# A change to a kernel

A Trainium2 kernel in raw Bass. Each change is traced through the code before it is run; then its result is given, and at the end why.

## The inputs

The reference program's inputs, by name, type and shape:

~~~text
x: float32 [3125, 32]
src: int32 [50000]
dst: int32 [50000]
edge_attr_3: float32 [50000, 3]
L0_gnn_W_gat: float32 [32, 128]
L0_gnn_attn_l: float32 [4, 32]
L0_gnn_attn_r: float32 [4, 32]
L0_gnn_W_ih: float32 [96, 128]
L0_gnn_W_hh: float32 [96, 32]
L0_gnn_b_ih: float32 [96]
L0_gnn_b_hh: float32 [96]
L1_gnn_stn1_w: float32 [125, 1, 64]
L1_gnn_stn1_b: float32 [64]
L1_gnn_stn2_w: float32 [125, 64, 64]
L1_gnn_stn2_b: float32 [64]
L1_gnn_stn3_w: float32 [64, 64]
L1_gnn_stn3_b: float32 [64]
L1_gnn_stn4_w: float32 [64, 3]
L1_gnn_stn4_b: float32 [3]
L1_gnn_conv_w: float32 [125, 32, 32]
L1_gnn_conv_b: float32 [32]
~~~

## The kernel

This version passes the check below. Parts that the changes do not touch are left out, as marked.

~~~python
from contextlib import ExitStack
import concourse.bass as bass
from concourse import mybir
F32 = mybir.dt.float32
F16 = mybir.dt.float16
BF16 = mybir.dt.bfloat16
I32 = mybir.dt.int32
U32 = mybir.dt.uint32
ALU = mybir.AluOpType
ACT = mybir.ActivationFunctionType
AX_X = mybir.AxisListType.X
N, FEAT, HEADS = 3125, 32, 4
E = 50000
KS, DIM = 5, 3
K = KS ** DIM
HID = 64
NB, BPC = 6, 21
CN = NB * BPC
NC = -(-N // CN)
# ... lines 20 to 36 left out
assert FULL == EP - 1 and EP * ET > E and NC * BPC == LO * HI and NG % 2 == 0 and NGR * GB == BPC
# ... lines 38 to 40 left out
G3 = 3 * FEAT
HW = G3 + 1
NROW = FEAT + DIM + 1
# ... lines 44 to 47 left out
    def link(ins):
        count[0] += 1
        ins.then_inc(sem, 1)
        eng.wait_ge(sem, base + count[0])
    return link, count
def node_prep(nc, ctx, a, k, bank):
# ... lines 54 to 57 left out
    xm = k.gh[:, :, 0:FEAT]
    sq = k.gh[:, :, FEAT:2 * FEAT]
    stat = sb("stat", [CN, 4, NC])
# ... lines 61 to 65 left out
    wih = sb("wih", [G3, HEADS, FEAT])
    whh = sb("whh", [G3, FEAT])
    bhh = sb("bhh", [CN, G3])
    wgatT = sb("wgatT", [FEAT, HEADS, FEAT])
    wihT = sb("wihT", [FEAT, HEADS, G3])
    whhT = sb("whhT", [FEAT, G3])
# ... lines 72 to 88 left out
    NQ = -(-NC // 4)
    def on_sync(sp):
# ... lines 91 to 95 left out
        for i, name in enumerate(("L0_gnn_attn_l", "L0_gnn_attn_r")):
# ... lines 97 to 99 left out
        for tile, source in (
                (wih[:, :, :].rearrange("g h o -> g (h o)"), a["L0_gnn_W_ih"]), (whh[:, :], a["L0_gnn_W_hh"]),
                (k.bih[:, :], a["L0_gnn_b_ih"].rearrange("(o f) -> o f", o=1).to_broadcast([CN, G3])),
                (bhh[:, :], a["L0_gnn_b_hh"].rearrange("(o f) -> o f", o=1).to_broadcast([CN, G3]))):
            sp.dma_start(tile, source).then_inc(gru_in, 16)
    def on_gpsimd(pool):
# ... lines 106 to 108 left out
        nc.gpsimd.affine_select(out=k.wc[:, :, G3:HW], in_=k.wc[:, :, G3:HW], compare_op=ALU.not_equal, fill=1.0,
                                base=-FEAT, pattern=[[0, HEADS], [0, 1]], channel_multiplier=1).then_inc(wc_clear, 1)
    def on_scalar(act):
        act.wait_ge(var_set, 1)
        nc.scalar.activation(stat[:, 2, :], stat[:, 1, :], ACT.Sqrt).then_inc(sd_set, 1)
        act.wait_ge(weights_turned, 1)
        nc.scalar.copy(wihT[:, :, :].rearrange("o h g -> o (h g)"), bank[6][0:FEAT, 0:HEADS * G3]).then_inc(turned_out, 1)
        nc.scalar.copy(wgatT[:, :, :].rearrange("o h f -> o (h f)"), bank[7][0:FEAT, 0:HEADS * FEAT])\
            .then_inc(turned_out, 1)
        nc.scalar.copy(whhT[:, :], bank[7][0:FEAT, HEADS * FEAT:HEADS * FEAT + G3]).then_inc(turned_out, 1)
        act.wait_ge(wc_done, 1)
        act.wait_ge(wc_clear, 2)
        nc.scalar.copy(k.wc[0:FEAT, :, 0:G3], bank[3][0:FEAT, 0:HEADS * G3].rearrange("f (h g) -> f h g", h=HEADS))\
            .then_inc(wc_set, 1)
        def gates_out(q):
            n = min(4, NC - 4 * q)
            act.wait_ge(gh_done, q + 1)
            nc.scalar.copy(k.gh[:, 4 * q:4 * q + n, :].rearrange("n c g -> n (c g)"), bank[6 + q % 2][0:CN, 0:n * G3])\
                .then_inc(gh_set, 1)
        for q in range(NQ):
# ... lines 129 to 134 left out
            if q >= 1:
                gates_out(q - 1)
        gates_out(NQ - 1)
    def on_tensor(pe):
        pe.wait_ge(gru_in, 64)
        pe.wait_ge(w_in, 48)
        for h in range(HEADS):
            nc.tensor.transpose(bank[6][0:FEAT, h * G3:(h + 1) * G3], wih[:, h, :], k.ident[0:G3, 0:G3])
            nc.tensor.transpose(bank[7][0:FEAT, h * FEAT:(h + 1) * FEAT], wgat[:, h, :], k.ident[0:FEAT, 0:FEAT])
        nc.tensor.transpose(bank[7][0:FEAT, HEADS * FEAT:HEADS * FEAT + G3], whh[:, :], k.ident[0:G3, 0:G3])\
            .then_inc(weights_turned, 1)
        pe.wait_ge(turned_out, 3)
        for h in range(HEADS):
            last = nc.tensor.matmul(bank[3][0:FEAT, h * G3:(h + 1) * G3], wgatT[:, h, :], wihT[:, h, :],
# ... lines 149 to 151 left out
        def turn(q):
            for c in range(4 * q, min(4 * q + 4, NC)):
                last = nc.tensor.transpose(bank[q % 2][0:FEAT, (c - 4 * q) * CN:(c - 4 * q + 1) * CN],
                                           k.tab_a[:, c, 0:FEAT], k.ident[0:CN, 0:CN])
            last.then_inc(h_turned, 1)
        turn(0)
        for q in range(NQ):
            if q + 1 < NQ:
# ... lines 160 to 163 left out
            for c in range(4 * q, min(4 * q + 4, NC)):
                nc.tensor.matmul(bank[2][0:CN, c * 8:(c + 1) * 8], hT[q % 2][:, c - 4 * q, :], wa[:, :],
                                 start=True, stop=True)
                last = nc.tensor.matmul(bank[6 + q % 2][0:CN, (c - 4 * q) * G3:(c - 4 * q + 1) * G3],
                                        hT[q % 2][:, c - 4 * q, :], whhT[:, :], start=True, stop=True)
            last.then_inc(gh_done, 1)
    def on_vector(dve):
        link, _ = links(dve, ln_step)
        link(nc.vector.memset(k.tab_a[:, :, FEAT:FEAT + 1], 1.0))
# ... lines 173 to 175 left out
        link(nc.vector.tensor_reduce(wa[:, :], wat[:, :, :, :].rearrange("p i h f -> p (i h) f"), AX_X, ALU.add))
        dve.wait_ge(x_in, 32)
        layer_norm(nc, dve, link, k.x[:, :, :], xm, sq, stat, k.tab_a[:, :, 0:FEAT], var_set, sd_set, 1)
        dve.sem_inc(h_set, 1)
        dve.wait_ge(gh_done, NQ)
        el = bank[2][0:CN, 0:NC * 8].rearrange("n (c w) -> n c w", w=8)
        link(nc.vector.tensor_copy(k.tab_a[:, :, FEAT + 1:TROW], el[:, :, 0:HEADS]))
        link(nc.vector.tensor_copy(k.er[:, :, :], el[:, :, HEADS:2 * HEADS]))
        dve.wait_ge(gh_set, NQ)
        link(nc.vector.tensor_tensor(k.gh[:, :, :], k.gh[:, :, :],
                                     bhh[:, :].unsqueeze(1).to_broadcast([CN, NC, G3]), ALU.add))
        link(nc.vector.tensor_tensor(k.gh[:, :, 0:2 * FEAT], k.gh[:, :, 0:2 * FEAT],
                                     k.bih[:, 0:2 * FEAT].unsqueeze(1).to_broadcast([CN, NC, 2 * FEAT]), ALU.add))
    return on_sync, on_gpsimd, on_scalar, on_tensor, on_vector
def build_sort(nc, a, k_nodes, src, dst, attr, sect, sect_count, slots_dram, drows_dram, rows_dram, ident):
    with ExitStack() as ctx:
# ... lines 192 to 198 left out
        attr_sb = sb("attr_sb", [EP, ET, DIM], F32)
# ... lines 200 to 224 left out
        sq = sb("sq", [1, 2, NC], F32)
# ... lines 226 to 242 left out
        before = [sb(f"before{k}", [EP, GT], F32) for k in range(2)]
# ... lines 244 to 246 left out
        bank = [ps(f"sort_bank{i}", [P, 512]) for i in range(8)]
# ... lines 248 to 437 left out
        def _(dve):
# ... lines 439 to 507 left out
            for k in range(2):
                link(nc.vector.tensor_reduce(cmax[:, k:k + 1], pref[k][:, :, ET:ET + 1].rearrange("l h o -> l (h o)"),
                                             AX_X, ALU.max))
# ... lines 511 to 514 left out
            for k in range(2):
                link(nc.vector.tensor_reduce(sq[:, k, :], crow[:, k, :].rearrange("o (c l) -> o c l", l=LPC),
                                             AX_X, ALU.max))
            sqf = sq[:, :, :].rearrange("o k c -> o (k c)")
# ... lines 519 to 521 left out
            for k in range(2):
                link(nc.vector.tensor_tensor_scan(scum[:, k, :], sq[:, k, :], zero_row[:, :], 0.0, ALU.add, ALU.add))
                link(nc.vector.tensor_tensor(sbase[:, k, :], scum[:, k, :], sq[:, k, :], ALU.subtract))
# ... lines 525 to 532 left out
            link(nc.vector.tensor_tensor(scount[:, 3:4], scount[:, 0:1], scount[:, 2:3], ALU.subtract))
# ... lines 534 to 547 left out
            def rank_group(g, i, h, first=False, counted=False, between=None):
                link, count = links(dve, rank_step, g * RANK_STEPS)
                dve.wait_ge(rows_in[h], i * 64 + 64)
                for k in range(2):
# ... lines 552 to 560 left out
                    link(nc.vector.tensor_tensor(pg_lo[k][:, :, :], pg[k][:, :, :], pg_hi[k][:, :, :], ALU.subtract))
# ... lines 562 to 578 left out
                for k in range(2):
# ... lines 580 to 582 left out
                    link(nc.vector.tensor_reduce(before[k][:, :], hsel[k][:, :, :], AX_X, ALU.add))
# ... lines 584 to 596 left out
                link(nc.vector.tensor_scalar(rec[h][:, :, 3:3 + DIM], attr_sb[:, bass.ds(g * GT, GT), :], 1.0, None,
# ... lines 598 to 603 left out
            with dve.Fori(1, NG // 2) as i:
                for h in range(2):
                    n = rank_group(i * 2 + h, i, h)
                    assert n == RANK_STEPS, n
# ... lines 608 to 618 left out
def keep_node_tiles(nc, ctx, k):
# ... lines 620 to 625 left out
    k.tab_a = sb("tab_a", [CN, NC, TROW])
    k.er = sb("er", [CN, NC, HEADS])
    k.wc = sb("wc", [FEAT + 1, HEADS, HW])
    k.gh = sb("gh", [CN, NC, G3])
    k.bih = sb("bih", [CN, G3])
    k.b2 = sb("b2", [HID, 1])
    k.b3 = sb("b3", [HID, 1])
    k.b4 = sb("b4", [CN, DIM])
    k.w3 = sb("w3", [HID, HID])
    k.w4 = sb("w4", [HID, DIM])
    k.inv_deg = sb("inv_deg", [CN, NC])
    k.shift = sb("shift", [CN, NC, DIM])
# ... lines 638 to 648 left out
def hat_weights(nc, link, k, pos, w, rise, fall, blocks):
    def knots(row):
        return k.pieces[:, row:row + 1, :].to_broadcast([P, blocks * DIM, KS])
    wv, rv, fv = (t.rearrange("p b d i -> p (b d) i") for t in (w, rise, fall))
    pv = pos.rearrange("p b d -> p (b d)").unsqueeze(2).to_broadcast([P, blocks * DIM, KS])
    nc.vector.tensor_tensor(rv, pv, knots(0), ALU.add)
    link(nc.vector.tensor_tensor(fv, knots(2), pv, ALU.subtract))
# ... lines 656 to 658 left out
def layer_norm(nc, dve, link, x, xm, sq, stat, h, var_set, sd_set, at):
    shape = [CN, NC, FEAT]
    link(nc.vector.tensor_reduce(stat[:, 0, :], x, AX_X, ALU.add))
    link(nc.vector.tensor_scalar(stat[:, 0, :], stat[:, 0, :], 1.0 / FEAT, None, ALU.mult))
    link(nc.vector.tensor_tensor(xm[:, :, :], x, stat[:, 0, :].unsqueeze(2).to_broadcast(shape), ALU.subtract))
    link(nc.vector.tensor_tensor(sq[:, :, :], xm[:, :, :], xm[:, :, :], ALU.mult))
    link(nc.vector.tensor_reduce(stat[:, 1, :], sq[:, :, :], AX_X, ALU.add))
    link(nc.vector.tensor_scalar(stat[:, 1, :], stat[:, 1, :], 1.0 / FEAT, 1e-5, ALU.mult, ALU.add))
    dve.sem_inc(var_set, 1)
    dve.wait_ge(sd_set, at)
    link(nc.vector.reciprocal(stat[:, 3, :], stat[:, 2, :]))
    link(nc.vector.tensor_tensor(xm[:, :, :], xm[:, :, :], stat[:, 3, :].unsqueeze(2).to_broadcast(shape), ALU.mult))
    link(nc.vector.tensor_scalar(h, xm[:, :, :], 0.0, None, ALU.max))
def rows_of(dram, f):
    return dram.rearrange("(c p) f -> p c f", p=CN)
def build_send(nc, a, k, slots_dram, drows_dram, h1_dram):
    with ExitStack() as ctx:
# ... lines 676 to 687 left out
        pos = sb("pos", [P, BPC, DIM])
        rise = sb("rise", [P, BPC, DIM, KS])
        fall = sb("fall", [P, BPC, DIM, KS])
        hat = sb("hat", [P, BPC, DIM, KS])
# ... lines 692 to 697 left out
        bank = [ctx.enter_context(nc.psum_tensor(f"send_bank{i}", [P, 512], F32)) for i in range(8)]
# ... lines 699 to 726 left out
        def _(sp):
# ... lines 728 to 744 left out
            sp.dma_start(k.b4[:, :], a["L1_gnn_stn4_b"].rearrange("(o f) -> o f", o=1).to_broadcast([CN, DIM]))\
# ... lines 746 to 750 left out
            sp.dma_start(rows_of(h1_dram, HID), v1[:, :, :]).then_inc(h1_out, 16)
# ... lines 752 to 784 left out
        def _(act):
# ... lines 786 to 807 left out
            nc.scalar.activation(e1[:, :, :], e1[:, :, :], ACT.Exp).then_inc(exp_set, 1)
# ... lines 809 to 841 left out
        def _(dve):
            link, count = links(dve, const2_step)
            for row, (v, odd, at) in enumerate(((0.0, 0.0, None), (0.0, -BIG, 1), (0.0, 0.0, None), (0.0, -BIG, 3))):
# ... lines 845 to 862 left out
            def section(s, first):
# ... lines 864 to 871 left out
                for g in range(NGR):
                    if not first:
                        dve.wait_ge(spread_done, s * NGR - (NGR - 1 - g))
                    nc.vector.tensor_tensor(
                        bd[:, g * GB:(g + 1) * GB, :], k.tab_a[:, bass.ds(c, 1), :].to_broadcast([CN, GB, TROW]),
# ... lines 877 to 887 left out
                link(nc.vector.tensor_scalar(pos[:, :, :], slot[:, :, 3:3 + DIM], float(KS - 1), None, ALU.mult))
# ... lines 889 to 913 left out
            with dve.Fori(1, sections) as s:
                n = section(s, False)
                assert n == SEND_STEPS, n
# ... lines 917 to 921 left out
            link(nc.vector.reciprocal(k.inv_deg[:, :], k.inv_deg[:, :]))
# ... lines 923 to 932 left out
def conv_tiles(nc, ctx, k, fi, prefix):
# ... lines 934 to 938 left out
    t.rise = sb("rise", [P, BPC, DIM, KS])
    t.fall = sb("fall", [P, BPC, DIM, KS])
    t.hat = sb("hat", [P, BPC, DIM, KS])
# ... lines 942 to 965 left out
def build_mid(nc, a, k, slots_dram, drows_dram, h1_dram, inv_dram, acc, gacc):
    with ExitStack() as ctx:
# ... lines 968 to 974 left out
        pos = sb("mid_pos", [P, BPC, DIM])
# ... lines 976 to 988 left out
        bank = [ctx.enter_context(nc.psum_tensor(f"mid_bank{i}", [P, 512], F32)) for i in range(8)]
# ... lines 990 to 1078 left out
        def _(act):
# ... lines 1080 to 1089 left out
            def weights(i):
                act.wait_ge(score_set, i + 1)
                nc.scalar.activation(wexp[:, :, :], score[:, :, :], ACT.Exp).then_inc(wexp_set, 1)
# ... lines 1093 to 1193 left out
        def _(dve):
# ... lines 1195 to 1197 left out
            def front(s, first, link):
# ... lines 1199 to 1202 left out
                link(nc.vector.tensor_scalar(pos[:, :, :], t.slot[:, :, 3:3 + DIM], float(KS - 1), None, ALU.mult))
# ... lines 1204 to 1234 left out
            def find_max(s, link):
                dve.wait_ge(masked_turned, s + 1)
                for h in range(2):
                    last = nc.vector.tensor_reduce(top[:, h, :], bank[4 + h][0:CN, 0:HEADS * P]
                                                   .rearrange("n (q e) -> n q e", e=P), AX_X, ALU.max)
# ... lines 1240 to 1257 left out
            def weigh(i, link):
                dve.wait_ge(erm_done, i + 1)
                erm = bank[5][:, 0:2 * EW].rearrange("p (b w) -> p b w", b=B2)
                link(nc.vector.tensor_tensor(score[:, :, :], drow[:, :, FEAT + 1:TROW], erm[:, :, 0:HEADS], ALU.add))
                link(nc.vector.scalar_tensor_tensor(score[:, :, :], score[:, :, :], 0.2, score[:, :, :],
                                                    ALU.mult, ALU.max))
                link(nc.vector.tensor_tensor(score[:, :, :], score[:, :, :], erm[:, :, HEADS:2 * HEADS], ALU.subtract))
                dve.sem_inc(score_set, 1)
                dve.wait_ge(wexp_set, i + 1)
                link(nc.vector.tensor_tensor(
                    masked[:, :, :, :], ohd[:, :, :].unsqueeze(3).to_broadcast([P, B2, NB, HEADS]),
                    wexp[:, :, :].unsqueeze(2).to_broadcast([P, B2, NB, HEADS]), ALU.mult))
                dve.sem_inc(weights_set, 1)
            def add_sums(i, link):
                dve.wait_ge(att_done, i)
                for h in range(2):
                    sl = gacc[:, bass.ds(chunk(1, i * 2 + (h - 2)), 1), :].rearrange("f c w -> f (c w)")
                    link(nc.vector.tensor_tensor(sl, sl, bank[6 + h][0:FEAT + 1, 0:BPC * NB * HEADS], ALU.add))
            def section_and_maxima(s, first):
                link, count = links(dve, first_half, s * FIRST_STEPS)
                front(s, first, link)
                if first:
                    nc.vector.memset(acc[:, :, :], 0.0)
                    nc.vector.memset(m_el[:, :, :], -BIG).then_inc(init_step, 1)
                    dve.wait_ge(init_step, 1)
                mix(s, 0, None if first else s * BPC - 2 * GB, link)
                mix(s, 1, None if first else s * BPC - GB, link)
                mask_el(s, link)
                mix(s, 2, None if first else s * BPC, link)
                if not first:
                    link(add_products(s))
                    dve.sem_inc(acc_set, 1)
                else:
                    dve.sem_inc(first_half, 1)
                    count[0] += 1
                find_max(s, link)
                assert count[0] == FIRST_STEPS, count[0]
            def section_and_sums(s, i, first):
                link, count = links(dve, second_half, i * SECOND_STEPS)
                front(s, False, link)
                mix(s, 0, s * BPC if first else s * BPC - 2 * GB, link)
                if not first:
                    add_sums(i, link)
                    dve.sem_inc(gacc_set, 1)
                    dve.sem_inc(drow_used, 1)
                else:
                    dve.sem_inc(second_half, 2)
                    count[0] += 2
                mix(s, 1, s * BPC if first else s * BPC - GB, link)
                destinations(s, i, first, link)
                mix(s, 2, s * BPC if first else s * BPC, link)
                link(add_products(s))
                dve.sem_inc(acc_set, 1)
                weigh(i, link)
                assert count[0] == SECOND_STEPS, count[0]
            FIRST_STEPS, SECOND_STEPS = 18, 20
            section_and_maxima(0, True)
            with dve.Fori(1, pairs) as s:
                section_and_maxima(s, False)
            link, count = links(dve, init_step, 1)
            link(nc.vector.tensor_copy(er_m[:, :, 0:HEADS], k.er[:, :, :]))
            link(nc.vector.tensor_tensor(m_el[:, :, :], m_el[:, :, :], k.er[:, :, :], ALU.add))
            link(nc.vector.scalar_tensor_tensor(er_m[:, :, HEADS:2 * HEADS], m_el[:, :, :], 0.2, m_el[:, :, :],
                                                ALU.mult, ALU.max))
            dve.wait_ge(gacc_clear, 1)
            section_and_sums(pairs, 0, True)
            with dve.Fori(1, halves) as i:
                section_and_sums(i + pairs, i, False)
            link, count = links(dve, init_step, 4)
            add_sums(halves, link)
            dve.sem_inc(gacc_set, 1)
            dve.sem_inc(drow_used, 1)
            destinations(sections, halves, False, link)
            link(add_products(sections))
            weigh(halves, link)
            add_sums(halves + 1, link)
def build_nodes(nc, a, k, inv_dram, acc, gacc, slots_dram, node3_dram):
    with ExitStack() as ctx:
        def sb(name, shape, dt=F32):
            return ctx.enter_context(nc.sbuf_tensor(name, shape, dt))
# ... lines 1338 to 1343 stand in the diff
        v = sb("n_v", [HID, 2, QW])
        e = sb("n_e", [HID, 2, QW])
        y3 = sb("n_y3", [HID, 2, QW])
        e3 = sb("n_e3", [HID, 2, QW])
        inv_row = sb("inv_row", [HID, NC * CN])
        nn = sb("n_n", [CN, NC, FEAT])
        xm = sb("n_xm", [CN, NC, FEAT])
        sq = sb("n_sq", [CN, NC, FEAT])
        stat = sb("n_stat", [CN, 4, NC])
        node3 = sb("n_node3", [CN, NC, NROW])
# ... lines 1354 to 1359 stand in the diff
        w_in = sem("last_w_in")
        gi_done = sem("gi_done")
        gi_out = sem("gi_out")
        act_in = sem("act_in")
        act_out = sem("act_out")
        rden_set = sem("rden_set")
        head_set = sem("head_set")
        halves_done = sem("halves_done")
        v_neg = sem("v_neg")
        v_exp = sem("v_exp")
        v_set = sem("v_set")
        lin_done = sem("lin_done")
        y_neg = sem("y_neg")
        y_exp = sem("y_exp")
        y_set = sem("y_set")
        shift_done = sem("n_shift_done")
        node3_set = sem("node3_set")
        node3_out = sem("node3_out")
        n_step = sem("n_step")
        block = ctx.enter_context(nc.Block())
        @block.sync
        def _(sp):
            for c0, c1 in ((0, 8), (8, NC)):
                sp.dma_start(inv_row[:, c0 * CN:c1 * CN], inv_dram[c0 * CN:c1 * CN].rearrange("(o n) -> o n", o=1)
                             .to_broadcast([HID, (c1 - c0) * CN])).then_inc(node3_out, 16)
                sp.wait_ge(node3_out, 16)
            sp.dma_start(k.slot[:, :, :].rearrange("p b w -> p (b w)"),
                         slots_dram[0:SROWS, :].rearrange("(p b) w -> p (b w)", b=BPC)).then_inc(first_in, 16)
            sp.dma_start(k.w[0:K, 0:FEAT // 2, :].rearrange("k u f -> k (u f)"),
                         a["L1_gnn_conv_w"].rearrange("k i o -> k (i o)")).then_inc(w_in, 16)
            sp.dma_start(k.w[:, FEAT, 0:FEAT], a["L1_gnn_conv_b"].rearrange("(o f) -> o f", o=1)
# ... lines 1391 to 1407 stand in the diff
            act.wait_ge(first_in, 16)
            first_indices(nc, k)
            first_head(0)
            first_head(1)
            for q in range(NQ):
                act.wait_ge(v_neg, q + 1)
                nc.scalar.activation(e[:, q % 2, 0:width(q)], e[:, q % 2, 0:width(q)], ACT.Exp).then_inc(v_exp, 1)
                if q >= 1:
# ... lines 1416 to 1433 stand in the diff
                if c >= NGATE:
                    pe.wait_ge(gi_out, c - (NGATE - 1))
                for h in range(HEADS):
                    last = nc.tensor.matmul(
                        gate_bank[c % NGATE][0:CN, h * HW:(h + 1) * HW],
                        gacc[:, c, :].rearrange("f (n h) -> f n h", h=HEADS)[:, :, h], k.wc[:, h, :], start=True, stop=True)
                last.then_inc(gi_done, 1)
            def add_halves(q):
                if q >= 2:
                    pe.wait_ge(v_neg, q - 1)
                nc.tensor.matmul(bank[4 + q % 2][0:HID, 0:width(q)], k.stack2[:, :],
                                 acc[:, 4 * q:4 * q + width(q) // CN, :].rearrange("f c n -> f (c n)"),
                                 start=True, stop=True).then_inc(halves_done, 1)
            def layer3(q):
                pe.wait_ge(v_set, q + 1)
                if q >= 2:
                    pe.wait_ge(y_neg, q - 1)
                nc.tensor.matmul(bank[2 + q % 2][0:HID, 0:width(q)], k.w3[:, :], v[:, q % 2, 0:width(q)],
                                 start=True, stop=True).then_inc(lin_done, 1)
            def layer4(q):
                pe.wait_ge(y_set, q + 1)
                for c in range(width(q) // CN):
                    last = nc.tensor.matmul(bank[6][0:CN, (4 * q + c) * DIM:(4 * q + c + 1) * DIM],
                                            y3[:, q % 2, c * CN:(c + 1) * CN], k.w4[:, :], start=True, stop=True)
                last.then_inc(shift_done, 1)
            add_halves(0)
            add_halves(1)
            gates(0)
# ... lines 1462 to 1478 stand in the diff
            def share(c):
                ps = gate_bank[c % NGATE][0:CN, 0:HEADS * HW].rearrange("n (h g) -> n h g", h=HEADS)
                dve.wait_ge(gi_done, c + 1)
                link(nc.vector.tensor_scalar(rden[:, c % NGATE, :], ps[:, :, G3:HW].rearrange("n h o -> n (h o)"), 1e-30,
                                             None, ALU.max))
                link(nc.vector.reciprocal(rden[:, c % NGATE, :], rden[:, c % NGATE, :]))
                dve.sem_inc(rden_set, 1)
            def gates_out(c):
                dve.wait_ge(head_set, c + 1)
                for h in range(1, HEADS):
                    link(nc.vector.scalar_tensor_tensor(gi[:, c, :], gate_bank[c % NGATE][0:CN, h * HW:h * HW + G3],
                                                        rden[:, c % NGATE, h:h + 1], gi[:, c, :], ALU.mult, ALU.add))
                dve.sem_inc(gi_out, 1)
            mlp = link
            def average(q):
                w, i = width(q), q % 2
                dve.wait_ge(halves_done, q + 1)
                dve.wait_ge(node3_out, 16 if 4 * q + width(q) // CN <= 8 else 32)
                if q >= 2:
                    dve.wait_ge(lin_done, q - 1)
                mlp(nc.vector.tensor_tensor(
                    v[:, i, 0:w], bank[4 + i][0:HID, 0:w], inv_row[:, 4 * q * CN:4 * q * CN + w], ALU.mult))
                nc.vector.tensor_scalar(e[:, i, 0:w], v[:, i, 0:w], k.b2[:, :], 0.0, ALU.add, ALU.min).then_inc(v_neg, 1)
            def elu2(q):
                w, i = width(q), q % 2
                mlp(nc.vector.tensor_scalar(v[:, i, 0:w], v[:, i, 0:w], k.b2[:, :], None, ALU.add))
                dve.wait_ge(v_exp, q + 1)
                nc.vector.scalar_tensor_tensor(v[:, i, 0:w], e[:, i, 0:w], -1.0, v[:, i, 0:w], ALU.add, ALU.max)\
                    .then_inc(v_set, 1)
            def bias3(q):
                w, i = width(q), q % 2
                dve.wait_ge(lin_done, q + 1)
                if q >= 2:
                    dve.wait_ge(shift_done, q - 1)
                mlp(nc.vector.tensor_scalar(y3[:, i, 0:w], bank[2 + i][0:HID, 0:w], k.b3[:, :], None, ALU.add))
                nc.vector.tensor_scalar(e3[:, i, 0:w], y3[:, i, 0:w], 0.0, None, ALU.min).then_inc(y_neg, 1)
            def elu3(q):
                w, i = width(q), q % 2
                dve.wait_ge(y_exp, q + 1)
                nc.vector.scalar_tensor_tensor(y3[:, i, 0:w], e3[:, i, 0:w], -1.0, y3[:, i, 0:w], ALU.add, ALU.max)\
                    .then_inc(y_set, 1)
            average(0)
            share(0)
            share(1)
# ... lines 1523 to 1574 stand in the diff
            return ctx.enter_context(nc.sbuf_tensor(name, shape, dt))
        def sem(name):
            return ctx.enter_context(nc.semaphore(name))
        t = conv_tiles(nc, ctx, k, FEAT, "last_")
        rows = [sb(f"last_rows{g}", [P, GB, NROW]) for g in range(NGR)]
        wt = k.w[0:K, 0:FEAT // 2, :].rearrange("k u (v f) -> k (u v) f", f=FEAT)
        bias = k.w[:, FEAT, 0:FEAT]
        ohn = sb("last_ohn", [P, BPC, NB])
        ohT = sb("last_ohT", [CN, P])
        bds = sb("last_bds", [CN, BPC, DIM])
        moved = sb("moved", [P, BPC, DIM])
        pos = sb("last_pos", [P, BPC, DIM])
        acc = sb("acc3", [P, NC, CN])
        res = sb("last_res", [CN, NC, FEAT])
        bank = [ctx.enter_context(nc.psum_tensor(f"last_bank{i}", [P, 512], F32)) for i in range(8)]
        slot_in = sem("last_slot_in")
        slot_used = sem("last_slot_used")
        index_set = sem("last_index_set")
        rows_in = [sem(f"last_rows_in{g}") for g in range(NGR)]
        oh_set = sem("last_oh_set")
        ohT_done = sem("last_ohT_done")
        ohT_set = sem("last_ohT_set")
        bds_set = sem("last_bds_set")
        shift_done = sem("last_shift_done")
        mixed_set = sem("last_mixed_set")
        sum_done = sem("last_sum_done")
        sum_set = sem("last_sum_set")
        out_done = sem("last_out_done")
        acc_set = sem("last_acc_set")
        last_step = sem("last_step")
        end_step = sem("last_end_step")
        turned = sem("last_turned")
        result_set = sem("result_set")
        result_out = sem("result_out")
        block = ctx.enter_context(nc.Block())
        @block.sync
        def _(sp):
            def load_slots(s):
                sp.dma_start(t.slot[:, :, :].rearrange("p b w -> p (b w)"),
                             slots_dram[bass.ds(s * SROWS, SROWS), :].rearrange("(p b) w -> p (b w)", b=BPC))\
                  .then_inc(slot_in, 16)
            sections = sp.value_load(k.sect_count[0:1, 0:1], min_val=NC, max_val=MAXSEC - 2)
            with sp.Fori(1, sections + 1) as s:
                sp.wait_ge(slot_used, s)
                sp.nop(nofuse=True)
                sp.wait_ge(index_set, s * NGR)
                sp.nop(nofuse=True)
                load_slots(s)
            sp.wait_ge(slot_in, sections * 16)
            sp.nop(nofuse=True)
            sp.wait_ge(result_set, 2)
            sp.dma_start(out_dram[0:(NC - 1) * CN, :].rearrange("(c p) f -> p c f", p=CN), res[:, 0:NC - 1, :])\
              .then_inc(result_out, 16)
            sp.dma_start(out_dram[(NC - 1) * CN:N, :], res[0:LAST, NC - 1, :]).then_inc(result_out, 16)
            sp.wait_ge(result_out, 32)
        @block.gpsimd
        def _(pool):
            sections = pool.value_load(k.sect_count[0:1, 0:1], min_val=NC, max_val=MAXSEC - 2)
            def fetch(s, first):
                for g in range(NGR):
                    if not first:
                        pool.wait_ge(index_set, s * NGR + (g + 1))
                        pool.wait_ge(mixed_set, s * NGR - (NGR - 1 - g))
                    pool.nop(nofuse=True)
                    for b in range(GB):
                        nc.gpsimd.indirect_dma_start(
                            rows[g][:, b, :], None, node3_dram[:, :],
                            bass.IndirectOffsetOnAxis(ap=t.index[g][:, b:b + 1], axis=0)).then_inc(rows_in[g], 16)
            fetch(0, True)
            with pool.Fori(1, sections) as s:
                fetch(s, False)
        @block.scalar
        def _(act):
            def indices(g):
                nc.scalar.copy(t.index[g][:, :], t.slot[:, g * GB:(g + 1) * GB, 1:2].bitcast(U32)
                               .rearrange("p b o -> p (b o)")).then_inc(index_set, 1)
            act.sem_inc(index_set, NGR)
            sections = act.value_load(k.sect_count[0:1, 0:1], min_val=NC, max_val=MAXSEC - 2)
            def one_hots_out(s):
                act.wait_ge(ohT_done, s + 1)
# ... lines 1655 to 1673 left out
        def _(pe):
# ... lines 1675 to 1679 left out
            def shift(s):
                pe.wait_ge(ohT_set, s + 1)
                pe.wait_ge(bds_set, s + 1)
                nc.tensor.matmul(bank[5][:, 0:BPC * DIM], ohT[:, :], bds[:, :, :].rearrange("n b w -> n (b w)"),
                                 start=True, stop=True).then_inc(shift_done, 1)
            def section(s, first):
                for g in range(NGR):
# ... lines 1687 to 1695 left out
                    if g == 1:
                        shift(s + 1)
# ... lines 1698 to 1706 left out
            shift(0)
# ... lines 1708 to 1717 left out
        def _(dve):
# ... lines 1719 to 1727 left out
            def sources(s, first, link):
# ... lines 1729 to 1733 left out
                link(nc.vector.tensor_tensor(
                    bds[:, :, :], k.shift[:, bass.ds(c, 1), :].to_broadcast([CN, BPC, DIM]),
                    k.bmask[:, :].unsqueeze(2).to_broadcast([CN, BPC, DIM]), ALU.mult))
                dve.sem_inc(bds_set, 1)
            def section(s, first):
# ... lines 1739 to 1742 left out
                dve.wait_ge(shift_done, s + 1)
                link(nc.vector.tensor_tensor(moved[:, :, :], t.slot[:, :, 3:3 + DIM],
                                             bank[5][:, 0:BPC * DIM].rearrange("p (b d) -> p b d", b=BPC),
                                             ALU.subtract))
                dve.sem_inc(slot_used, 1)
                for g in range(NGR):
                    b0, b1 = g * GB, (g + 1) * GB
                    dve.wait_ge(rows_in[g], s * (GB * 16) + GB * 16)
                    link(nc.vector.tensor_tensor(pos[:, b0:b1, :], moved[:, b0:b1, :], rows[g][:, :, FEAT:FEAT + DIM],
# ... lines 1752 to 1775 left out
            link(nc.vector.tensor_tensor(k.x1[:, :, :], k.x1[:, :, :], bias.unsqueeze(1).to_broadcast([CN, NC, FEAT]),
                                         ALU.add))
            section(0, True)
            with dve.Fori(1, sections) as s:
                n = section(s, False)
                assert n == LAST_STEPS, n
# ... lines 1782 to 1784 left out
            for h, (c0, c1) in enumerate(((0, 16), (16, NC))):
                dve.wait_ge(turned, h + 1)
                part = res[:, c0:c1, :]
                link(nc.vector.tensor_tensor(
                    part, bank[6 + h][0:CN, 0:(c1 - c0) * FEAT].rearrange("n (c f) -> n c f", f=FEAT),
                    k.inv_deg[:, c0:c1].unsqueeze(2).to_broadcast([CN, c1 - c0, FEAT]), ALU.mult))
                link(nc.vector.tensor_tensor(part, part, k.x1[:, c0:c1, :], ALU.add))
# ... lines 1792 to 1796 left out
def build(nc, a, out):
# ... lines 1798 to 1800 left out
    node3_dram = nc.dram_tensor("node3", (NC * CN, NROW), F32).ap()
    inv_dram = nc.dram_tensor("inv_deg_dram", (NC * CN,), F32).ap()
    rows_dram = nc.dram_tensor("key_rows", (4, EP * ET), F16).ap()
    with ExitStack() as ctx:
# ... lines 1805 to 1810 left out
        k.x1 = k.x
        with nc.sbuf_tensor("acc2", [P, NC, CN], F32) as acc, \
                nc.sbuf_tensor("gacc", [FEAT + 1, NC, BPC * NB * HEADS], F32) as gacc:
            build_mid(nc, a, k, slots_dram, drows_dram, h1_dram, inv_dram, acc, gacc)
            build_nodes(nc, a, k, inv_dram, acc, gacc, slots_dram, node3_dram)
        build_last(nc, a, k, slots_dram, node3_dram, out)
# ... lines 1817 to 1832 left out
~~~

## The check

Each version is built for the chip and then run in the instruction-level simulator with its race detector on. The run must end, and the outputs must be finite and agree with the reference within bounds. A version can fail by a data race, a semaphore race, a deadlock, NaN or inf, wrong values, a read of memory that it has not written, or a refusal by the build. The simulator fills memory that was never written with NaN and refuses most reads of bytes that still belong to an earlier tile.

## Change 1, to the kernel above

~~~diff
--- before.py
+++ after.py
@@ -1338,6 +1338,7 @@
         def sem(name):
             return ctx.enter_context(nc.semaphore(name))
         NGATE = 3
+        PARTS = ((0, 11), (11, 19), (19, NC))
         rden = sb("n_rden", [CN, NGATE, HEADS])
         gi = sb("n_gi", [CN, NC, G3])
         QW = 4 * CN
@@ -1354,6 +1355,9 @@
         bank = [ctx.enter_context(nc.psum_tensor(f"n_bank{i}", [P, 512], F32)) for i in range(8)]
         gate_bank = (bank[0], bank[1], bank[7])
         NQ = -(-NC // 4)
+        SLOTS = {(3, 0): (0, 1), (3, 1): (0, 2), (3, 2): (0, 3), (4, 0): (0, 4), (4, 1): (0, 5),
+                 (5, 1): (1, 1), (5, 2): (1, 2), (6, 0): (1, 3), (6, 1): (1, 4), (6, 2): (1, 5)}
+        assert NQ == 7 and NC == 3 * NQ + 4 and PARTS[0][1] <= 12 and PARTS[1][1] <= 19
         def width(q):
             return min(4, NC - 4 * q) * CN
         first_in = sem("last_first_in")
@@ -1391,17 +1395,29 @@
                          .to_broadcast([CN, FEAT])).then_inc(w_in, 16)
             sp.wait_ge(w_in, 32)
             sp.wait_ge(node3_out, 32)
-            sp.wait_ge(node3_set, 2)
-            sp.dma_start(rows_of(node3_dram, NROW), node3[:, :, :]).then_inc(node3_out, 16)
-            sp.wait_ge(node3_out, 48)
+            for p, (c0, c1) in enumerate(PARTS):
+                sp.wait_ge(node3_set, p + 2)
+                sp.dma_start(rows_of(node3_dram[c0 * CN:c1 * CN, :], NROW), node3[:, c0:c1, :]).then_inc(node3_out, 16)
+            sp.wait_ge(node3_out, 32 + 16 * len(PARTS))
         @block.gpsimd
         def _(pool):
             nc.gpsimd.memset(node3[:, :, FEAT + DIM:NROW], 0.0).then_inc(node3_set, 1)
         @block.scalar
         def _(act):
-            def apply(i, ap, function):
-                act.wait_ge(act_in, i)
+            def apply(p, i, ap, function):
+                act.wait_ge(act_in, 4 * p + i)
                 nc.scalar.activation(ap, ap, function).then_inc(act_out, 1)
+            def gate(p, i):
+                c0, c1 = PARTS[p]
+                if i == 1:
+                    apply(p, i, gi[:, c0:c1, 0:2 * FEAT], ACT.Sigmoid)
+                elif i == 2:
+                    apply(p, i, nn[:, c0:c1, :], ACT.Tanh)
+                elif i == 3:
+                    apply(p, i, nn[:, c0:c1, :], ACT.Exp)
+                else:
+                    act.wait_ge(act_in, 4 * p + i)
+                    nc.scalar.activation(stat[:, 2, c0:c1], stat[:, 1, c0:c1], ACT.Sqrt).then_inc(act_out, 1)
             def first_head(c):
                 act.wait_ge(rden_set, c + 1)
                 nc.scalar.mul(gi[:, c, :], gate_bank[c % NGATE][0:CN, 0:G3], rden[:, c % NGATE, 0:1]).then_inc(head_set, 1)
@@ -1416,18 +1432,17 @@
                     act.wait_ge(y_neg, q)
                     nc.scalar.activation(e3[:, (q - 1) % 2, 0:width(q - 1)], e3[:, (q - 1) % 2, 0:width(q - 1)],
                                          ACT.Exp).then_inc(y_exp, 1)
-                first_head(2 * q + 2)
-                first_head(2 * q + 3)
+                for j in range(3):
+                    first_head(3 * q + 2 + j)
+                    if (q, j) in SLOTS and SLOTS[q, j][1] < 5:
+                        gate(*SLOTS[q, j])
             act.wait_ge(y_neg, NQ)
             nc.scalar.activation(e3[:, (NQ - 1) % 2, 0:width(NQ - 1)], e3[:, (NQ - 1) % 2, 0:width(NQ - 1)],
                                  ACT.Exp).then_inc(y_exp, 1)
-            for c in range(2 * NQ + 2, NC):
-                first_head(c)
-            apply(1, gi[:, :, 0:2 * FEAT], ACT.Sigmoid)
-            apply(2, nn[:, :, :], ACT.Tanh)
-            apply(3, nn[:, :, :], ACT.Exp)
-            act.wait_ge(act_in, 4)
-            nc.scalar.activation(stat[:, 2, :], stat[:, 1, :], ACT.Sqrt).then_inc(act_out, 1)
+            first_head(NC - 2)
+            first_head(NC - 1)
+            for i in range(1, 5):
+                gate(2, i)
         @block.tensor
         def _(pe):
             def gates(c):
@@ -1462,17 +1477,16 @@
             gates(1)
             gates(2)
             for q in range(NQ):
-                gates(2 * q + 3)
+                gates(3 * q + 3)
                 layer3(q)
                 if q + 2 < NQ:
                     add_halves(q + 2)
-                gates(2 * q + 4)
+                gates(3 * q + 4)
                 if q >= 1:
                     layer4(q - 1)
-            gates(2 * NQ + 3)
+                gates(3 * q + 5)
+            gates(NC - 1)
             layer4(NQ - 1)
-            for c in range(2 * NQ + 4, NC):
-                gates(c)
         @block.vector
         def _(dve):
             link, count = links(dve, n_step)
@@ -1523,52 +1537,79 @@
             gates_out(0)
             share(2)
             gates_out(1)
+            def gru(p, i):
+                c0, c1 = PARTS[p]
+                n = c1 - c0
+                g, gh, t, z = gi[:, c0:c1, :], k.gh[:, c0:c1, :], nn[:, c0:c1, :], xm[:, c0:c1, :]
+                if i == 1:
+                    rz = g[:, :, 0:2 * FEAT]
+                    link(nc.vector.tensor_tensor(rz, rz, gh[:, :, 0:2 * FEAT], ALU.add))
+                    dve.sem_inc(act_in, 1)
+                    link(nc.vector.tensor_tensor(g[:, :, 2 * FEAT:G3], g[:, :, 2 * FEAT:G3],
+                                                 k.bih[:, 2 * FEAT:G3].unsqueeze(1).to_broadcast([CN, n, FEAT]), ALU.add))
+                    return
+                dve.wait_ge(act_out, 4 * p + i - 1)
+                if i == 2:
+                    link(nc.vector.tensor_tensor(t, g[:, :, 0:FEAT], gh[:, :, 2 * FEAT:G3], ALU.mult))
+                    link(nc.vector.tensor_tensor(t, t, g[:, :, 2 * FEAT:G3], ALU.add))
+                    dve.sem_inc(act_in, 1)
+                elif i == 3:
+                    link(nc.vector.tensor_tensor(z, k.tab_a[:, c0:c1, 0:FEAT], t, ALU.subtract))
+                    link(nc.vector.tensor_tensor(z, z, g[:, :, FEAT:2 * FEAT], ALU.mult))
+                    link(nc.vector.tensor_tensor(z, z, t, ALU.add))
+                    link(nc.vector.tensor_scalar(t, z, 0.0, None, ALU.min))
+                    dve.sem_inc(act_in, 1)
+                    link(nc.vector.tensor_scalar(z, z, 0.0, None, ALU.max))
+                elif i == 4:
+                    x1, mean, var = k.x1[:, c0:c1, :], stat[:, 0, c0:c1], stat[:, 1, c0:c1]
+                    link(nc.vector.scalar_tensor_tensor(z, t, -1.0, z, ALU.add, ALU.add))
+                    link(nc.vector.tensor_tensor(x1, k.x[:, c0:c1, :], z, ALU.add))
+                    link(nc.vector.tensor_reduce(mean, x1, AX_X, ALU.add))
+                    link(nc.vector.tensor_scalar(mean, mean, 1.0 / FEAT, None, ALU.mult))
+                    link(nc.vector.tensor_tensor(z, x1, mean.unsqueeze(2).to_broadcast([CN, n, FEAT]), ALU.subtract))
+                    link(nc.vector.tensor_tensor(sq[:, c0:c1, :], z, z, ALU.mult))
+                    link(nc.vector.tensor_reduce(var, sq[:, c0:c1, :], AX_X, ALU.add))
+                    link(nc.vector.tensor_scalar(var, var, 1.0 / FEAT, 1e-5, ALU.mult, ALU.add))
+                    dve.sem_inc(act_in, 1)
+                else:
+                    inv = stat[:, 3, c0:c1]
+                    link(nc.vector.reciprocal(inv, stat[:, 2, c0:c1]))
+                    link(nc.vector.tensor_tensor(z, z, inv.unsqueeze(2).to_broadcast([CN, n, FEAT]), ALU.mult))
+                    link(nc.vector.tensor_scalar(node3[:, c0:c1, 0:FEAT], z, 0.0, None, ALU.max))
+                    link(nc.vector.tensor_copy(node3[:, c0:c1, FEAT:FEAT + DIM], k.shift[:, c0:c1, :]))
+                    dve.sem_inc(node3_set, 1)
+            def moves(q):
+                c0, c1 = 4 * q, min(4 * q + 4, NC)
+                dve.wait_ge(shift_done, q + 1)
+                link(nc.vector.tensor_tensor(k.shift[:, c0:c1, :],
+                                             bank[6][0:CN, c0 * DIM:c1 * DIM].rearrange("n (c d) -> n c d", d=DIM),
+                                             k.b4[:, :].unsqueeze(1).to_broadcast([CN, c1 - c0, DIM]), ALU.add))
+            dve.wait_ge(node3_set, 1)
             for q in range(NQ):
                 elu2(q)
                 if q + 1 < NQ:
                     average(q + 1)
-                share(2 * q + 3)
-                gates_out(2 * q + 2)
-                if q >= 1:
-                    elu3(q - 1)
-                share(2 * q + 4)
-                gates_out(2 * q + 3)
-                bias3(q)
-            share(2 * NQ + 3)
-            gates_out(2 * NQ + 2)
+                for j in range(3):
+                    share(3 * q + 3 + j)
+                    gates_out(3 * q + 2 + j)
+                    if (q, j) in SLOTS:
+                        gru(*SLOTS[q, j])
+                    if j == 0 and q >= 2:
+                        moves(q - 2)
+                    if j == 0 and q >= 1:
+                        elu3(q - 1)
+                    if j == 1:
+                        bias3(q)
+            share(NC - 1)
+            gates_out(NC - 2)
+            moves(NQ - 2)
             elu3(NQ - 1)
-            for c in range(2 * NQ + 3, NC):
-                if c + 1 < NC:
-                    share(c + 1)
-                gates_out(c)
-            def elu(v, e, i):
-                link(nc.vector.tensor_scalar(e, v, 0.0, None, ALU.min))
-                dve.sem_inc(act_in, 1)
-                link(nc.vector.tensor_scalar(v, v, 0.0, None, ALU.max))
-                dve.wait_ge(act_out, i)
-                link(nc.vector.scalar_tensor_tensor(v, e, -1.0, v, ALU.add, ALU.add))
-            rz = gi[:, :, 0:2 * FEAT]
-            link(nc.vector.tensor_tensor(rz, rz, k.gh[:, :, 0:2 * FEAT], ALU.add))
-            dve.sem_inc(act_in, 1)
-            link(nc.vector.tensor_tensor(gi[:, :, 2 * FEAT:G3], gi[:, :, 2 * FEAT:G3],
-                                         k.bih[:, 2 * FEAT:G3].unsqueeze(1).to_broadcast([CN, NC, FEAT]), ALU.add))
-            dve.wait_ge(act_out, 1)
-            link(nc.vector.tensor_tensor(nn[:, :, :], gi[:, :, 0:FEAT], k.gh[:, :, 2 * FEAT:G3], ALU.mult))
-            link(nc.vector.tensor_tensor(nn[:, :, :], nn[:, :, :], gi[:, :, 2 * FEAT:G3], ALU.add))
-            dve.sem_inc(act_in, 1)
-            dve.wait_ge(act_out, 2)
-            link(nc.vector.tensor_tensor(xm[:, :, :], k.tab_a[:, :, 0:FEAT], nn[:, :, :], ALU.subtract))
-            link(nc.vector.tensor_tensor(xm[:, :, :], xm[:, :, :], gi[:, :, FEAT:2 * FEAT], ALU.mult))
-            link(nc.vector.tensor_tensor(xm[:, :, :], xm[:, :, :], nn[:, :, :], ALU.add))
-            elu(xm[:, :, :], nn[:, :, :], 3)
-            link(nc.vector.tensor_tensor(k.x1[:, :, :], k.x[:, :, :], xm[:, :, :], ALU.add))
-            layer_norm(nc, dve, link, k.x1[:, :, :], xm, sq, stat, node3[:, :, 0:FEAT], act_in, act_out, 4)
-            dve.wait_ge(shift_done, NQ)
-            link(nc.vector.tensor_tensor(node3[:, :, FEAT:FEAT + DIM],
-                                         bank[6][0:CN, 0:NC * DIM].rearrange("n (c d) -> n c d", d=DIM),
-                                         k.b4[:, :].unsqueeze(1).to_broadcast([CN, NC, DIM]), ALU.add))
-            link(nc.vector.tensor_copy(k.shift[:, :, :], node3[:, :, FEAT:FEAT + DIM]))
-            dve.sem_inc(node3_set, 1)
+            gates_out(NC - 1)
+            gru(2, 1)
+            gru(2, 2)
+            moves(NQ - 1)
+            for i in range(3, 6):
+                gru(2, i)
 def build_last(nc, a, k, slots_dram, node3_dram, out_dram):
     with ExitStack() as ctx:
         def sb(name, shape, dt=F32):
~~~

### Trace

1. Hunks in order.
- Constants: adds `PARTS`, `SLOTS` and an assert; no new tile or semaphore.
- Sync: `node3` is stored in three DMAs, each after `node3_set` reaches p+2; final wait on `node3_out`.
- Scalar: adds `gate(p, i)` on slices of `gi`, `nn`, `stat`; three `first_head` calls per trip instead of two.
- Tensor: three `gates` per trip, then `gates(NC - 1)`, `layer4(NQ - 1)`.
- Vector: `gru(p, i)` and `moves(q)` replace the tail; `moves` reads bank 6 during the loop and writes `k.shift`.

2. Constants. CN = 126 and NC = ceil(3125/126) = 25; NQ = 7. 3·7+4 = 25, 11 <= 12 and 19 <= 19, so the assert holds. `PARTS` covers 0..10, 11..18, 19..24 without gap or overlap.

3. Is every chunk handled once and in order?
- PE: gates 0,1,2; trip 0 gives 3,4,5; trip 3 gives 12,13,14; trip 6 gives 21,22,23; then 24.
- Vector: share 0,1,2 and gates_out 0,1 come first (the prologue lines shown). Trip 0 gives share 3,4,5 and gates_out 2,3,4; trip 6 gives share 21,22,23 and gates_out 20,21,22; then share 24, gates_out 23, 24.
- ACT: first_head 0,1; trip 0 gives 2,3,4; trip 6 gives 20,21,22; then 23, 24.
Each semaphore value matches its chunk.

4. Can the new PE order stall? `gates(c)` waits `gi_out` c-2, that is, gates_out(c-3).
- gates(3q+3) needs gates_out(3q), from vector trip q-1, j=1 (for q=0, the prologue).
- gates(3q+4) sits behind `layer3(q)`, which needs elu2(q), the first vector call of trip q, and bias3(q-2). It also needs gates_out(3q+1), trip q-1, j=2.
- gates(3q+5) sits behind `layer4(q-1)`, needing `y_set` q from elu3(q-1). That runs in trip q at j=0, while share(3q+5) is called at j=2.
- gates(3q+5) itself needs gates_out(3q+2), called at j=0.
At trip 6: gates(23) needs gates_out(20), j=0. gates(24) needs gates_out(21), j=1, before share(24). No cycle.

5. Can ACT block the vector engine? In trip q, ACT waits v_neg q+1 (average(q), earlier) and y_neg q (bias3(q-1), trip q-1, j=1). first_head(3q+2+j) needs share(3q+2+j), always called before gates_out of that chunk. A `gate` stands after first_head of its slot; its `act_in` comes from the gru of that slot, which follows gates_out(3q+2+j), whose head_set is already given. At the end, y_neg 7 comes from bias3(6). elu3(6) needs y_exp 7, which ACT issues before first_head(23), yet gates_out(23) precedes elu3(6). ACT issues that exp without needing elu3, so both proceed.

6. `act_in` and `act_out` counts. Part 0 makes both reach 4, part 1 makes 8, part 2 makes 12. gate(1,1) waits act_in 5; gru(1,1) gives it. gru(1,5) waits act_out 8; gate(1,4), at slot (6,1), gives it. gru(2,5) waits 12. gru i=5 adds nothing to `act_in`, and ACT skips i=5 through `SLOTS[q, j][1] < 5`. Every value has one producer in sequence.

7. Is `gi` finished when gru reads it? At (3,0), gates_out(11) has just run; part 0 needs up to 10. At (5,1), gates_out(18) has just run; part 1 needs up to 18 exactly. Its additions go through `link`, so they have completed. Part 2 starts after gates_out(24). Later first_head and gates_out writes use higher chunks than the Sigmoid slice.

8. Do ACT and vector collide inside a part? While Sigmoid runs on columns 0:64, vector adds to 64:96. During Exp on `nn`, `gru` changes only `z` in `xm`. During Sqrt, between gru(0,4) and gru(0,5), moves and elu3 touch `k.shift`, `y3`, `e3`. Part slices of `stat` are disjoint. The arithmetic gives max(z,0) + exp(min(z,0)) - 1, adds it to `k.x`, then normalises per chunk, so splitting by chunk keeps the values.

9. Does `moves` read bank 6 while PE writes it? The Trainium skill's PSUM page says two engines on one bank and quadrant collide even at different columns, so disjoint columns would not help. In trip q, moves(q-2) waits shift_done q-1, meaning layer4(q-2) has finished; the tensor engine page states that matmuls complete in program order. The next writer, layer4(q-1), has `pe.wait_ge(y_set, q + 1)` with its own argument, thus y_set q, supplied by elu3(q-1). That call stands after `moves(q - 2)` in the j==0 branch, and moves ends in `link`. Numbers: trip 2, moves(0) waits 1, layer4(1) waits y_set 2 from elu3(1), issued later. Trip 6: moves(4), then elu3(5) releases layer4(5). After the loop, moves(5) waits 6 before elu3(6) releases layer4(6). moves(6) waits 7, after the last writer. The collision is closed in every trip.

10. Could moves deadlock? layer4(q-2) is issued in PE trip q-1 behind gates(3q+1), which needs gates_out(3q-2), from trip q-2; its y_set comes from elu3(q-2) in trip q-1. Both precede moves(q-2) in trip q.

11. Is `k.shift` filled before its copy? gru(0,5) at (4,1) needs columns 0..10; moves(2), trip 4 j=0, has filled 0..11. gru(1,5) at (6,2) needs up to 18; moves(4) filled up to 19. gru(2,5) follows moves(6), which fills chunk 24.

12. Buffer reuse. share(3q+3+j) overwrites `rden` of chunk 3q+j; gates_out has by then reached 3q+1+j. add_halves, average, elu2, layer3, bias3 keep their relative order and waits; bias3(q) still waits shift_done q-1 for `y3`. Nothing loosened.

13. Stores. Vector waits node3_set 1 before adding, so 2, 3, 4 mean memset plus parts 0, 1, 2. Each DMA reads chunks vector no longer writes, and DRAM row ranges are disjoint. `node3_out` is 32 before the first part and 80 = 32 + 48 at the end. The DMA page warns about shared semaphores in flight: partial counts can mislead. Only the full total 80 is awaited here. average(6), called in trip 5, can run beside the part 0 store, but its threshold 32 was already reached before that store was issued, and vector had passed it in average(2).

14. Legality. Vector and ACT slices are SBUF fp32; moves has one PSUM input and one SBUF input, and `k.b4` was loaded earlier. No space grows.

15. The riskiest new access is the early bank 6 read in `moves`, closed by its place before elu3, whose `y_set` gates the next layer4. No fault was found in the printed lines; the forecast is that the check passes.

Verdict before the run: it passes the check (chance of passing: 93 in 100).

### Result

The version passed the check. It also gave the right result on a Trainium2 chip.

## Why change 1 passed

A near version failed with a data race:

~~~text
PsumBankConflict: PSUM bank conflict (core 0): DVE READ(n_bank6) and the earlier PE WRITE(n_bank6) both use PSUM bank 6, partitions 0-31, and nothing orders them: the earlier instruction is PE instruction #6037 and engine DVE is only synchronized with PE instructions through #6033.
Prior Instruction I-5335 :  PE Matmult out=[dt.float32@n_bank6_set+45:[[512, 126], [1, 3]]] in=[dt.float32@w4_set:[[3, 64], [1, 3]], dt.float32@n_y3_set+882:[[1008, 64], [1, 126]]] start_tensor_calc=True stop_tensor_calc=True tile_size=(64, 128) tile_position=(0, 0)  update:S[n_shift_done]++1
[cut]
~~~

From that version to this one:

~~~diff
--- before.py
+++ after.py
@@ -1577,14 +1577,12 @@
                     link(nc.vector.tensor_tensor(z, z, inv.unsqueeze(2).to_broadcast([CN, n, FEAT]), ALU.mult))
                     link(nc.vector.tensor_scalar(node3[:, c0:c1, 0:FEAT], z, 0.0, None, ALU.max))
-                    if p < 2:
-                        moves(p)
+                    link(nc.vector.tensor_copy(node3[:, c0:c1, FEAT:FEAT + DIM], k.shift[:, c0:c1, :]))
                     dve.sem_inc(node3_set, 1)
-            def moves(p):
-                c0, c1 = PARTS[p]
-                dve.wait_ge(shift_done, -(-c1 // 4))
+            def moves(q):
+                c0, c1 = 4 * q, min(4 * q + 4, NC)
+                dve.wait_ge(shift_done, q + 1)
                 link(nc.vector.tensor_tensor(k.shift[:, c0:c1, :],
                                              bank[6][0:CN, c0 * DIM:c1 * DIM].rearrange("n (c d) -> n c d", d=DIM),
                                              k.b4[:, :].unsqueeze(1).to_broadcast([CN, c1 - c0, DIM]), ALU.add))
-                link(nc.vector.tensor_copy(node3[:, c0:c1, FEAT:FEAT + DIM], k.shift[:, c0:c1, :]))
             dve.wait_ge(node3_set, 1)
             for q in range(NQ):
@@ -1597,4 +1595,6 @@
                     if (q, j) in SLOTS:
                         gru(*SLOTS[q, j])
+                    if j == 0 and q >= 2:
+                        moves(q - 2)
                     if j == 0 and q >= 1:
                         elu3(q - 1)
@@ -1603,9 +1603,10 @@
             share(NC - 1)
             gates_out(NC - 2)
+            moves(NQ - 2)
             elu3(NQ - 1)
             gates_out(NC - 1)
             gru(2, 1)
             gru(2, 2)
-            moves(2)
+            moves(NQ - 1)
             for i in range(3, 6):
                 gru(2, i)
~~~

The easiest place to break was the early read of bank 6 in `moves`, since `layer4` still writes that bank in later trips. The order holds because `moves(q - 2)` stands before `elu3(q - 1)`. It waits `shift_done` q-1 and reads through `link`, and only then does `elu3(q - 1)` bring `y_set` to q, the value `layer4(q-1)` waits for. In trip 4, `moves(2)` waits 3, and `elu3(3)` then releases `layer4(3)`. After the loop `moves(NQ - 2)` likewise precedes `elu3(NQ - 1)`.

The near version called `moves(0)` inside `gru(0, 5)`, at slot (4, 1). It waited `shift_done` 3, but `elu3(3)` at j = 0 had already released `layer4(3)`. The message agrees: output offset 45 is 15·3, chunk 15, and the `n_y3` offset 882 is 504 + 3·126, half 1, fourth block. That is the last matmul of `layer4(3)`, PE #6037, while DVE was synchronized only through #6033, four matmuls short.

The deciding rule is bank-wide: chunks 0 to 10 and chunk 15 use disjoint columns, yet conflict. It comes from the message, and the Trainium skill's PSUM page says the same per bank and 32-partition quadrant.

The trace in hindsight. The forecast was right. Step 9 decided it: it asked whether `moves` meets a `layer4` write in bank 6 and closed this with the place of `elu3`, the very order the near version lacked. Recounted: trip 2 waits 1, trip 6 waits 5, after the loop 6 and 7. Step 8 lists `moves` and `elu3` between `gru(0,4)` and `gru(0,5)` but omits `share(16)` and `gates_out(15)`; these touch `rden` and chunk 15 of `gi`, so the finding stands. Step 14's "`k.b4` was loaded earlier" rests partly on left-out lines, because the wait for that load is not printed; the pass settles it in the simulator. The pass also agrees with the deadlock walks of steps 4, 5 and 10.

To carry over. When a PSUM read is moved from after a loop into it, find the next matmul into the same bank, whatever its columns, and check that the semaphore releasing that matmul is raised only after the read completes.
